# A change to a kernel

A Trainium2 kernel in raw Bass. Each change is traced through the code before it is run; then its result is given, and at the end why.

## The inputs

From the reference program:

~~~python
kernel_name = 'mk_gps_d2_gnn_r8_571f91'
~~~

The reference program's inputs, by name, type and shape:

~~~text
x: float32 [6250, 256]
src: int32 [206250]
dst: int32 [206250]
L0_gnn_Wq: float32 [256, 256]
L0_gnn_bq: float32 [256]
L0_gnn_Wk: float32 [256, 256]
L0_gnn_bk: float32 [256]
L0_gnn_Wv: float32 [256, 256]
L0_gnn_bv: float32 [256]
L0_gnn_Wo: float32 [256, 256]
L0_gnn_bo: float32 [256]
L0_mix_W_qkv: float32 [256, 768]
L0_mix_b_qkv: float32 [768]
L0_mix_W_out: float32 [256, 256]
L0_mix_b_out: float32 [256]
L0_ffn_W1: float32 [256, 1024]
L0_ffn_b1: float32 [1024]
L0_ffn_Wg: float32 [1024, 8]
L0_ffn_bg: float32 [8]
L0_ffn_Wd: float32 [8, 1024, 256]
L0_ffn_bd: float32 [8, 256]
L1_gnn_W_left: float32 [512, 256]
L1_gnn_b_left: float32 [256]
L1_gnn_W_right: float32 [256, 256]
L1_mix_Wq: float32 [256, 256]
L1_mix_bq: float32 [256]
L1_mix_Wk: float32 [256, 256]
L1_mix_bk: float32 [256]
L1_mix_Wv: float32 [256, 256]
L1_mix_bv: float32 [256]
L1_mix_Wfc: float32 [256, 256]
L1_mix_bfc: float32 [256]
L1_ffn_W_gat: float32 [256, 16]
L1_ffn_att_src: float32 [4, 4]
L1_ffn_att_dst: float32 [4, 4]
L1_ffn_b_gat: float32 [16]
L1_ffn_ln_gamma: float32 [16]
L1_ffn_ln_beta: float32 [16]
L1_ffn_W1: float32 [4, 256, 512]
L1_ffn_b1: float32 [4, 512]
L1_ffn_W2: float32 [4, 512, 256]
L1_ffn_b2: float32 [4, 256]
L1_ffn_edge_index: int32 [2, 131072]
~~~

## The kernel

This version passes the check below. Parts that the changes do not touch are left out, as marked.

~~~python
from contextlib import ExitStack
import numpy as np
import concourse.bass as bass
from concourse import mybir
ALU = mybir.AluOpType
ACT = mybir.ActivationFunctionType
F32 = mybir.dt.float32
BF16 = mybir.dt.bfloat16
I32 = mybir.dt.int32
AX = mybir.AxisListType
P = 128
N = 6250
C = 256
NT = 50
# ... lines 15 to 25 left out
def after_dma(eng, sem, t, per=1):
    wait_reg(eng, sem, (t + 1 + PRIME) * (16 * per))
def loaded(eng, sem, t, s, per=1, slots=2):
    wait_reg(eng, sem, (t - s) * (16 * per // slots) + 16 * per)
class Chain:
    def __init__(self, eng, sem, per):
        self.eng, self.sem, self.per = eng, sem, per
# ... lines 33 to 66 left out
def semaphores(nc, c, before="", after=""):
    held = []
    def sem(name):
        held.append(nc.alloc_semaphore(before + name + after))
        return held[-1]
# ... lines 72 to 80 left out
def row_of(ap):
    return ap.rearrange("(a n) -> a n", a=1)
def prime(sp, sems, dma_sems=()):
# ... lines 84 to 93 left out
        sem = semaphores(nc, c)
# ... lines 95 to 141 left out
BLK = 13
LA = 1612
NBA = LA // BLK
HEADS = 8
DK = C // HEADS
NSUP = 806
STEP = 2 * P
NSTEP = 856
SC = 7
NSP = SC * P
CS = 8
CT = 2 * CS
NCH = NSTEP // CS
TW = 3 * P + 1
D33 = DK + 1
VW = HEADS * D33
KW = C + VW
class LaneLists:
# ... lines 160 to 164 left out
        sb = lambda name, shape, dt=F32: c.enter_context(nc.sbuf_tensor("l_" + name, shape, dt))
# ... lines 166 to 173 left out
        self.same_done, self.kept = sem("l_same_done"), sem("l_kept")
# ... lines 175 to 182 left out
    def keep(self, sp):
        sp.wait_ge(self.in_done, 64)
        sp.wait_ge(self.same_done, 1)
        sp.dma_start(self.k.SRCL, self.k.srci[:]).then_inc(self.kept, 16)
        sp.dma_start(self.k.SAMEL, self.k.same[:]).then_inc(self.kept, 16)
        sp.wait_ge(self.kept, 32)
# ... lines 189 to 191 left out
    def dve_start(self, dve):
        k, dstf = self.k, self.dstf
        link = self.link = Chain(dve, self.dve_done, None)
# ... lines 195 to 202 left out
        dve.tensor_tensor(k.same[:, 1:LA], dstf[:, 1:LA], dstf[:, 0:LA - 1], ALU.is_equal).then_inc(self.same_done, 1)
# ... lines 204 to 225 left out
def project_nodes(nc, k, w):
    W3 = 6 * C
    with ExitStack() as c:
        sb = lambda name, shape, dt=F32: c.enter_context(nc.sbuf_tensor(name, shape, dt))
        sem = semaphores(nc, c)
# ... lines 231 to 268 left out
        q2_done, acc_done = sem("q2_done"), sem("acc_done")
# ... lines 270 to 273 left out
        tiles = [var_ready, rstd_ready, xn_done, xT_ps, xT_sb, proj_done, evac_done, mean_done, sq_done,
# ... lines 275 to 301 left out
        def _(sp):
# ... lines 303 to 307 left out
            for tile, src, o, n in [(braw, w["L0_gnn_bq"], 0, C), (braw, w["L0_gnn_bk"], C, C), (braw, w["L0_gnn_bv"], 2 * C, C),
                                    (bcat, w["L0_mix_b_qkv"], 3 * C, 3 * C)]:
                sp.dma_start(tile[:, o:o + n], src.partition_broadcast(P)).then_inc(w_in, 16)
# ... lines 311 to 339 left out
        def _(dve):
# ... lines 341 to 388 left out
            dve.tensor_copy(bcat[:, 0:3 * C].rearrange("p (g h d) -> p g h d", g=3, h=HEADS), by_head(braw[:])).then_inc(w_turned, 1)
# ... lines 390 to 398 left out
            dve.tensor_scalar(cn[:], cr[:], 1e-12, float(np.sqrt(N)), ALU.max, ALU.mult).then_inc(fin, 1)
# ... lines 400 to 406 left out
        def _(act):
            step = Chain(act, act_step, 2)
            def head(t, s):
                after(act, xT_ps, t)
                after(act, proj_done, t - 1)
                act.activation(xT[:], psT[:], ACT.Copy).then_inc(xT_sb, 1)
# ... lines 413 to 426 left out
        def _(pe):
# ... lines 428 to 442 left out
            def tail(t, s, fill):
# ... lines 444 to 451 left out
                last.then_inc(acc_done, 1)
# ... lines 453 to 464 left out
def rank_nodes(nc, k, cnt, nt, length, start, pos_i, inc_i, tag):
    with ExitStack() as c:
        sb = lambda name, shape, dt=F32: c.enter_context(nc.sbuf_tensor(name + tag, shape, dt))
        sem = semaphores(nc, c, after=tag)
# ... lines 469 to 473 left out
        psA = c.enter_context(nc.psum_tensor("psA" + tag, [P, 512], F32))
        psB = c.enter_context(nc.psum_tensor("psB" + tag, [P, 512], F32))
        summed, step = sem("summed"), sem("rank_step")
# ... lines 477 to 505 left out
def at(eng, sem, c, per, i):
    v = c * per + i + 1
    if not isinstance(v, int) or v > 0:
        wait_reg(eng, sem, v)
def plan_steps(nc, k, w):
    with ExitStack() as c:
        sb = lambda name, shape, dt=F32: c.enter_context(nc.sbuf_tensor("p_" + name, shape, dt))
        sem = semaphores(nc, c, before="p_")
# ... lines 514 to 521 left out
        a_i, bsc_i = sb("a_i", [P, SC], I32), sb("bsc_i", [P, SC], I32)
        bsr, first = sb("bsr", [1, NSP]), sb("first", [1, NSP])
        ls, ld = sb("ls", [P, SC, STEP], I32), sb("ld", [P, SC, STEP], I32)
        lsf, ldf, rel = (sb(x, [P, SC, STEP]) for x in ("lsf", "ldf", "rel"))
# ... lines 526 to 528 left out
        flg = sb("flg", [P, SC, 2, 4])
        turned = sb("turned", [P, NSP, 2])
        turned_i = sb("turned_i", [P, NSP, 2], I32)
        psA = c.enter_context(nc.psum_tensor("p_psA", [P, 512], F32))
# ... lines 533 to 540 stand in the diff
        TT = 2 * NSP
        def on_steps(ap):
            return ap.rearrange("(c p) -> p c", p=P)
        def on_tiles(ap):
            return ap.rearrange("(c p g) -> p c g", p=P, g=2)
        @block.sync
        def _(sp):
# ... lines 548 to 550 left out
            sp.dma_start(row_of(k.SRCP[EA:NSUP * STEP]), pad[:, 0, :]).then_inc(copied, 16)
            sp.dma_start(row_of(k.DSTP[EA:NSUP * STEP]), pad[:, 1, :]).then_inc(copied, 16)
            sp.dma_start(row_of(k.DLAST[0:1]), none[:]).then_inc(ends_out, 16)
            sp.dma_start(row_of(k.DFIRST[TT:TT + 1]), none[:]).then_inc(ends_out, 16)
            sp.wait_ge(b_done, 2)
            sp.dma_start(on_steps(k.STEPB), bsc[:], allow_slow_non_contiguous=True).then_inc(steps_out, 16)
            sp.dma_start(on_steps(k.STEPI), bsc_i[:], allow_slow_non_contiguous=True).then_inc(steps_out, 16)
            sp.wait_ge(steps_out, 32)
            sp.dma_start(bsr[:], row_of(k.STEPB)).then_inc(steps_in, 16)
            sp.dma_start(k.step_i[:], row_of(k.STEPI)).then_inc(steps_in, 16)
            sp.wait_ge(ends_done, 2)
            sp.dma_start(on_tiles(k.DFIRST[0:TT]), df[:], allow_slow_non_contiguous=True).then_inc(ends_out, 16)
            sp.dma_start(on_tiles(k.DLAST[1:TT + 1]), dz[:], allow_slow_non_contiguous=True).then_inc(ends_out, 16)
# ... lines 564 to 571 stand in the diff
            sp.wait_ge(flags_done, 1)
            sp.dma_start(k.FLG.rearrange("(c p g) f -> p c (g f)", p=P, g=2), flg[:].rearrange("p c g f -> p c (g f)")).then_inc(kept, 16)
# ... lines 574 to 580 stand in the diff
            pool.memset(pad[:, 1, :], N).then_inc(padded, 1)
            pool.memset(none[:], -7.0).then_inc(padded, 1)
            pool.iota(sidx_i[:], [[P, SC]], 0, 1).then_inc(padded, 1)
            pool.memset(T3[:, :, 0:1], -BIG).then_inc(padded, 1)
# ... lines 585 to 587 left out
            for lst, tab in ((ld, k.DSTP), (ls, k.SRCP)):
                for j in range(SC):
                    pool.indirect_dma_start(lst[:, j, :], None, tab.rearrange("(a b) -> a b", b=STEP),
                                            bass.IndirectOffsetOnAxis(ap=a_i[:, j:j + 1], axis=0)).then_inc(gathered, 16)
        @block.tensor
        def _(pe):
            pe.matmul(psA[:, 0:NT], k.ones[:], k.cnt[:], start=True, stop=True).then_inc(summed, 1)
            for r in range(2):
                pe.wait_ge(lists_done, 1 + 2 * r)
                if r:
                    pe.wait_ge(turn_sb, 1)
                for i in range(2 * SC):
                    table = rel if r == 0 else lsf
# ... lines 601 to 603 left out
        def _(dve):
# ... lines 605 to 624 left out
            link(dve.tensor_tensor(cmp[:], sidx[:].unsqueeze(2).to_broadcast([P, SC, NT]),
                                   TI[:].unsqueeze(1).to_broadcast([P, SC, NT]), ALU.is_ge))
            link(dve.tensor_reduce(bs[:], cmp[:], AX.X, ALU.add))
            link(dve.tensor_tensor(cmp[:], cmp[:], dl[:].unsqueeze(1).to_broadcast([P, SC, NT]), ALU.mult))
            link(dve.tensor_reduce(xs[:], cmp[:], AX.X, ALU.add))
            link(dve.tensor_tensor(a[:], sidx[:], xs[:], ALU.subtract))
            dve.tensor_scalar(a_i[:], a[:], float(NSUP - 1), None, ALU.min).then_inc(a_done, 1)
            dve.tensor_scalar(bsc[:], bs[:], float(NT - 1), None, ALU.min).then_inc(b_done, 1)
            dve.wait_ge(b_done, 1)
# ... lines 634 to 641 stand in the diff
            dve.tensor_copy(df[:].rearrange("p c g -> p (c g)"), d[:, :, 0]).then_inc(ends_done, 1)
            dve.tensor_copy(dz[:].rearrange("p c g -> p (c g)"), d[:, :, P - 1]).then_inc(ends_done, 1)
            for j in range(SC):
                last = dve.tensor_scalar(rel[:, j, :], ldf[:, j, :], b128[:, j:j + 1], None, ALU.subtract)
            last.then_inc(lists_done, 1)
            dve.wait_ge(lists_done, 1)
# ... lines 648 to 651 left out
            dve.tensor_scalar(T3[:, :, P + 1:TW], T3[:, :, P + 1:TW], -BIG, None, ALU.mult).then_inc(lists_done, 1)
            dve.tensor_copy(lsf[:], ls[:]).then_inc(lists_done, 1)
# ... lines 654 to 664 left out
            dve.tensor_scalar(flg[:, :, :, 3], both[:], -1.0, None, ALU.add).then_inc(flags_done, 1)
# ... lines 666 to 674 left out
def window_masks(nc, k):
    with ExitStack() as c:
        sb = lambda name, shape, dt=F32: c.enter_context(nc.sbuf_tensor("wm_" + name, shape, dt))
        sem = semaphores(nc, c, before="wm_")
# ... lines 679 to 681 left out
        made, step = sem("made"), sem("step")
        block = c.enter_context(nc.Block())
        @block.gpsimd
        def _(pool):
            pool.iota(col_i[:], [[1, P]], 0, 0).then_inc(made, 1)
            pool.iota(part_i[:], [[1, 1]], 0, 1).then_inc(made, 1)
        @block.vector
        def _(dve):
            link = Chain(dve, step, None)
            link.start_once()
            dve.wait_ge(made, 2)
            link(dve.tensor_scalar(low_i[:], part_i[:], HEADS - 1, None, ALU.bitwise_and))
            link(dve.tensor_scalar(part_i[:], part_i[:], 3, None, ALU.logical_shift_right))
            link(dve.tensor_scalar(col_i[:], col_i[:], HEADS - 1, None, ALU.bitwise_and))
            link(dve.tensor_copy(low[:], low_i[:]))
            link(dve.tensor_copy(high[:], part_i[:]))
            link(dve.tensor_copy(colh[:], col_i[:]))
            link(dve.tensor_scalar(k.selh[:], k.iota[:, 0:HEADS], low[:, 0:1], None, ALU.is_equal))
            link(dve.tensor_scalar(k.maskj[:], k.iota[:, 0:CT], high[:, 0:1], None, ALU.is_equal))
            link(dve.tensor_scalar(k.selT[:], colh[0:HEADS, :], k.part[0:HEADS, 0:1], None, ALU.is_equal))
# ... lines 702 to 708 stand in the diff
        kv = sb("kv", [P, 2, CT, KW])
        oht = sb("oht", [P, 2, CT * P])
        oh = k.hold[:, 0:2 * CT * P].rearrange("p (s t n) -> p s t n", s=2, t=CT)
        t3 = k.hold[:, 2 * CT * P:2 * CT * P + 2 * TW].rearrange("p (s f) -> p s f", s=2)
# ... lines 713 to 719 stand in the diff
        R, E = (sb(n, [P, P]) for n in ("R", "E"))
        rhs1 = sb("rhs1", [P, 2, CT])
        xs, ys, rhs2 = sb("xs", [HEADS, CT + 1]), sb("ys", [HEADS, CT + 1]), sb("rhs2", [HEADS, 2, CT])
        junk, inr = sb("junk", [P, 2, CT]), sb("inr", [P, 2])
        fd, fx, gm, ohrow = sb("fd", [HEADS, 1]), sb("fx", [HEADS, 1]), sb("gm", [HEADS, HEADS]), sb("ohrow", [HEADS, P])
        psQ = c.enter_context(nc.psum_tensor("e_psQ", [P, 2, 4, C], F32))
        psA = c.enter_context(nc.psum_tensor("e_psA", [P, 2, 512], F32))
        psX = c.enter_context(nc.psum_tensor("e_psX", [P, 512], F32))
# ... lines 728 to 742 stand in the diff
        def chunks(eng, body):
            body(0, 0)
            body(1, 1)
            with eng.Fori(1, (NCH - 3) // 2) as j:
# ... lines 747 to 749 left out
                body(i, i % 2)
        def first_of(i):
            return isinstance(i, int) and i == 0
        def last_of(i):
# ... lines 754 to 763 stand in the diff
            def ahead(i, s):
                at(sp, q_ps, i - 2, 4, 3)
                sp.dma_start(oht[:, s, :], k.REL.rearrange("s e -> (s e)")[bass.ds(i * CT * P, CT * P)].partition_broadcast(P))\
# ... lines 767 to 781 stand in the diff
            def body(i, s):
                if inside(i + 2):
                    ahead(i + 2, s)
                if inside(i + 1):
                    behind(i + 1, 1 - s)
# ... lines 787 to 792 stand in the diff
                loaded(pool, idx_in[s], i, s)
                for g in range(4):
                    at(pool, agg_ps, i - 2, CS, 2 * g + 1)
                    for t in range(4 * g, 4 * g + 4):
                        pool.indirect_dma_start(kv[:, s, t, :], None, k.KV,
                                                bass.IndirectOffsetOnAxis(ap=idx[:, s, t:t + 1], axis=0)).then_inc(kv_in[s][g], 16)
# ... lines 799 to 833 stand in the diff
                                     acc[:, bass.ds(b[t // 2 % 4] + 1, 1), 0:C].rearrange("p a n -> p (a n)"), start=True, stop=True)
                last.then_inc(q_ps, 1)
            def turn_scores(i):
# ... lines 837 to 853 stand in the diff
                expand(0, 0, g, b)
            turn_scores(0)
            b = windows(mybir.EngineType.PE, CS, 4)
            expand(1, 1, 0, b)
            expand(1, 1, 1, b)
            def body(i, s):
                more = inside(i + 1)
# ... lines 861 to 877 stand in the diff
                at(pe, pv_done, i - 1, 4, 3)
                pe.transpose(psP[:, 0:P], E[:], k.ident[:]).then_inc(p_ps, 1)
                if inside(i + 2):
                    b = windows(mybir.EngineType.PE, i * CS + 2 * CS, 4)
                    expand(i + 2, s, 0, b)
# ... lines 883 to 896 stand in the diff
            dve.memset(xs[:], -BIG).then_inc(set_done, 1)
            dve.memset(ys[:], -BIG).then_inc(set_done, 1)
            dve.wait_ge(set_done, 2)
            link = Chain(dve, x_step, LINKS)
            def score(i, s, g):
                tiles = slice(4 * g, 4 * g + 4)
                loaded(dve, kv_in[s][g], i, s, per=4)
                at(dve, q_ps, i, 4, g)
                dve.tensor_tensor(kv[:, s, tiles, 0:C], psQ[:, g % 2], kv[:, s, tiles, 0:C], ALU.mult).then_inc(mul_done, 1)
                at(dve, mul_done, i, 4, g)
                dve.tensor_reduce(S[:, tiles, :], kv[:, s, tiles, 0:C].rearrange("p t (h d) -> p t h d", h=HEADS), AX.X, ALU.add)\
                    .then_inc(s_done, 1)
            def scans(i, s):
# ... lines 910 to 913 left out
                dve.tensor_tensor(rhs1[:], k.maskj[:].unsqueeze(1).to_broadcast([P, 2, CT]),
                                  FL[:, P - 1:P + 1].unsqueeze(2).to_broadcast([P, 2, CT]), ALU.mult).then_inc(x1_done, 1)
            def carries(i, s):
# ... lines 917 to 921 left out
                dve.tensor_tensor(rhs2[:, 1, :], ys[:, 1:CT + 1], flg[:, s, 1:CT + 1, 0], ALU.add).then_inc(x2_done, 1)
# ... lines 923 to 939 left out
            def weigh(i, s, g):
                tiles = slice(4 * g, 4 * g + 4)
                v = kv[:, s, tiles, C:KW].rearrange("p t (h d) -> p t h d", h=HEADS)
                if g == 0:
                    at(dve, p_ps, i, 1, 0)
                p = psP[:, 4 * g * HEADS:(4 * g + 4) * HEADS].rearrange("p (t h) -> p t h", h=HEADS)\
                    .unsqueeze(3).to_broadcast([P, 4, HEADS, D33])
                dve.tensor_tensor(v, p, v, ALU.mult).then_inc(pv_done, 1)
            def correct(i, b):
                at(dve, fac_ps, i, 1, 0)
# ... lines 950 to 991 stand in the diff
                weigh(i, s, 0)
                correct(i, b)
# ... lines 994 to 1007 stand in the diff
    with ExitStack() as c:
        sb = lambda name, shape, dt=F32: c.enter_context(nc.sbuf_tensor(name + tag, shape, dt))
        sem = semaphores(nc, c, after=tag)
# ... lines 1011 to 1017 left out
        ends_in, step, exp_done, spread, turned, joined, stored, pool_set = (sem("j_" + n) for n in (
# ... lines 1019 to 1023 left out
        def _(sp):
            sp.dma_start(ends[:], table.rearrange("(p i) f -> p i f", i=length)[:, length - 1, :]).then_inc(ends_in, 16)
# ... lines 1026 to 1037 left out
        def _(dve):
            link = Chain(dve, step, None)
            link.start_once()
            dve.tensor_scalar(diag[:], k.ident[:], last_node, None, ALU.mult).then_inc(diag_done, 1)
# ... lines 1042 to 1046 left out
            for h in range(heads):
                if H:
                    m = D1 * H + h
                    dve.tensor_scalar(diag[:], k.ident[:], ends[:, m:m + 1], None, ALU.mult).then_inc(diag_done, 1)
# ... lines 1051 to 1055 left out
                    dve.wait_ge(exp_done, h + 1)
# ... lines 1057 to 1067 left out
        def _(act):
            if H:
                for h in range(H):
                    act.wait_ge(x_done, h + 1)
                    act.activation(X[:], X[:], ACT.Exp, scale=scale).then_inc(exp_done, 1)
        @block.tensor
        def _(pe):
            pe.wait_ge(diag_done, 1)
            pe.matmul(ps[:, 0:P], k.ones[:], diag[:], start=True, stop=True).then_inc(spread, 1)
            for h in range(heads):
                if H:
                    pe.wait_ge(diag_done, h + 2)
                    pe.matmul(ps[:, 0:P], k.ones[:], diag[:], start=True, stop=True).then_inc(spread, 1)
                pe.wait_ge(wm_done, h + 1)
                pe.transpose(psW[:, 0:P], X[:], k.ident[:]).then_inc(turned, 1)
# ... lines 1083 to 1088 left out
TG = EG // P
HG = 64
LG = EG // P + HG
HE = 4
SB = 8
class GatCount:
# ... lines 1095 to 1098 left out
        sb = lambda name, shape, dt=F32: c.enter_context(nc.sbuf_tensor("c_" + name, shape, dt))
# ... lines 1100 to 1127 left out
    def dve_start(self, dve):
        k, nat, nat_i, tmp_i = self.k, self.nat, self.nat_i, self.tmp_i
        link = self.link = Chain(dve, self.setup, None)
        link.start_once()
        dve.wait_ge(self.nat_in, 32)
        dve.tensor_scalar(nat[:, 0, :], nat_i[:, 0, :], float(N - 1), None, ALU.min).then_inc(self.nat_done, 1)
# ... lines 1134 to 1153 left out
def attention_output(nc, k, w):
    with ExitStack() as c:
        sb = lambda name, shape, dt=F32: c.enter_context(nc.sbuf_tensor("b_" + name, shape, dt))
        sem = semaphores(nc, c, before="b_")
        wo, wout = sb("wo", [P, KC, C]), sb("wout", [P, KC, C])
        bias, bias2 = sb("bias", [P, C]), sb("bias2", [P, C])
# ... lines 1160 to 1169 left out
        step, z_done, att_done, ps_T, sb_T, ps_O, xb_done, out_done = (sem(n) for n in (
            "step", "z_done", "att_done", "ps_T", "sb_T", "ps_O", "xb_done", "out_done"))
        count = GatCount(nc, k, w, c, sem)
# ... lines 1173 to 1175 left out
        def _(sp):
# ... lines 1177 to 1180 left out
            sp.dma_start(bias[:], w["L0_mix_b_out"].partition_broadcast(P)).then_inc(w_in, 16)
            sp.dma_start(bias2[:], w["L0_gnn_bo"].partition_broadcast(P)).then_inc(w_in, 16)
# ... lines 1183 to 1194 left out
        def _(dve):
            link = Chain(dve, step, None)
            link.start_once()
            def attend(t, s):
# ... lines 1199 to 1201 left out
                dve.tensor_tensor(att[:, s, :].rearrange("p (d h) -> p h d", h=HEADS), v, r, ALU.mult).then_inc(att_done, 1)
            def finish(t, s, first=False):
# ... lines 1204 to 1207 left out
                dve.tensor_tensor(xo[:, s, :], xt[:, s, :], bias[:], ALU.add).then_inc(xb_done, 1)
# ... lines 1209 to 1233 left out
        def _(act):
            def body(t, s):
                after(act, ps_T, t)
                after(act, ps_O, t - 2)
                act.activation(aT[:, s], psT[:, 0:6], ACT.Copy).then_inc(sb_T, 1)
# ... lines 1239 to 1267 left out
        sb = lambda name, shape, dt=F32: c.enter_context(nc.sbuf_tensor("o_" + name, shape, dt))
# ... lines 1269 to 1271 left out
        self.oht = sb("oht", [P, 2, SB, P])
# ... lines 1273 to 1316 left out
        link = Chain(dve, self.setup, None)
# ... lines 1318 to 1411 left out
GT = 5
# ... lines 1413 to 1417 left out
def routed_ffn(nc, k, w, second, x_in_dram, x_out_dram):
    EX = 4 if second else 8
# ... lines 1420 to 1422 left out
    with ExitStack() as c:
        sb = lambda name, shape, dt=F32: c.enter_context(nc.sbuf_tensor(name + tag, shape, dt))
        sem = semaphores(nc, c, after=tag)
# ... lines 1426 to 1436 left out
        if not second:
            wg, bg = sb("wg", [P, MH, EX]), sb("bg", [P, EX])
            L, X8, oh, cand = (sb(n, [P, GT, EX]) for n in ("L", "X8", "oh", "cand"))
# ... lines 1440 to 1534 left out
        def _(dve):
# ... lines 1536 to 1580 left out
            def body(g, s, more):
# ... lines 1582 to 1586 left out
                for i in range(GT):
                    acc = xg[:, s, i, :]
# ... lines 1589 to 1616 left out
        def _(act):
            act.wait_ge(w_in, 16 * (16 if second else 20))
            def body(g, s, more):
# ... lines 1620 to 1625 left out
                for m in range(MH):
                    if sort and m in breaks:
                        sort.act_step(act, *slot(g, breaks.index(m)))
                    for h in range(2):
                        after_step(act, hp_done, g, HS, 2 * m + h)
                        act.activation(H[:, m, h * HALF:(h + 1) * HALF], psH[:, h, 0:HALF], ACT.Gelu,
                                       bias=b1[:, m:m + 1]).then_inc(h_done, 1)
# ... lines 1633 to 1694 left out
def normed_nodes(nc, k, w):
    CA = C + 1
    with ExitStack() as c:
        sb = lambda name, shape, dt=F32: c.enter_context(nc.sbuf_tensor("n_" + name, shape, dt))
        sem = semaphores(nc, c, before="n_")
# ... lines 1700 to 1706 left out
        set_done, var_ready, rstd_ready, xn_done, xm_done, acc_done, stored, ln_step, fin = (sem(n) for n in (
# ... lines 1708 to 1778 left out
def fold_second_layer(nc, k, w):
    CA = C + 1
    with ExitStack() as c:
        sb = lambda name, shape, dt=F32: c.enter_context(nc.sbuf_tensor("g_" + name, shape, dt))
        sem = semaphores(nc, c, before="g_")
# ... lines 1784 to 1799 left out
        w_in, iota_done, step, turned, turned_sb, mm, mm_sb = (sem(n) for n in (
# ... lines 1801 to 1893 left out
SLE = 4
def edge_sums(nc, k):
    with ExitStack() as c:
        sb = lambda name, shape, dt=F32: c.enter_context(nc.sbuf_tensor("s_" + name, shape, dt))
        sem = semaphores(nc, c, before="s_")
        idx = sb("idx", [P, SLE, BLK], I32)
# ... lines 1900 to 1902 left out
        idx_in = [sem(f"idx_in{s}") for s in range(SLE)]
        x_in = [sem(f"x_in{s}") for s in range(SLE)]
        stored = [sem(f"stored{s}") for s in range(SLE)]
        step, sums_done, set_done, carried = sem("step"), sem("sums_done"), sem("set_done"), sem("carried")
# ... lines 1907 to 1964 left out
def second_layer_nodes(nc, k, w):
    with ExitStack() as c:
        sb = lambda name, shape, dt=F32: c.enter_context(nc.sbuf_tensor("m_" + name, shape, dt))
        sem = semaphores(nc, c, before="m_")
        idx = sb("idx", [P, 2, 2], I32)
# ... lines 1970 to 1987 left out
        stored_x, stored_g, ln_step, step = sem("stored_x"), sem("stored_g"), sem("ln_step"), sem("step")
# ... lines 1989 to 2007 left out
        def _(pool):
            def gather(t, s):
                after(pool, idx_done, t)
                after(pool, hn_done, t - 2)
                for i, tab in enumerate((k.PS, k.INS)):
                    pool.indirect_dma_start(r[:, s, i, :], None, tab,
                                            bass.IndirectOffsetOnAxis(ap=idx[:, s, i:i + 1], axis=0)).then_inc(r_in[s], 16)
# ... lines 2015 to 2019 left out
        def _(dve):
# ... lines 2021 to 2026 left out
            def index(t, s):
# ... lines 2028 to 2030 left out
                dve.tensor_copy(idx[:, s, 1:2], k.inc_i[:, bass.ds(t, 1)]).then_inc(idx_done, 1)
            def body(t, s):
# ... lines 2033 to 2037 left out
                dve.tensor_scalar(hn[:], rsum[:], rc[:, bass.ds(t, 1)], None, ALU.mult).then_inc(hn_done, 1)
# ... lines 2039 to 2066 left out
        def _(act):
            def body(t, s):
                after(act, ps_T, t)
                after(act, ps_O, t - 1)
                act.activation(hT[:], psT[:], ACT.Copy).then_inc(sb_T, 1)
                after(act, ps_U, t)
                after(act, ps_G, t - 1)
                act.activation(yT[:], psU[:], ACT.Copy).then_inc(sb_U, 1)
# ... lines 2075 to 2103 left out
def gat_edges(nc, k):
    GB = 16
    R = 24
    with ExitStack() as c:
        sb = lambda name, shape, dt=F32: c.enter_context(nc.sbuf_tensor("t_" + name, shape, dt))
        sem = semaphores(nc, c, before="t_")
# ... lines 2110 to 2113 left out
        same, bias = sb("same", [P, LG]), sb("bias", [P, LG])
        gn = sb("gn", [P, NT, R])
        gr = sb("gr", [P, 2, GB, R])
        idx = sb("idx", [P, 2, GB], I32)
        first_f, first_i, g0 = sb("first_f", [P, 1]), sb("first_i", [P, 1], I32), sb("g0", [P, R])
        sd_in, gn_in, zeroed, zero_st, placed, z_in, first_done, g0_in, moved, idx_done, step, e_done, x_done, p_done, stored = (
            sem(n) for n in ("sd_in", "gn_in", "zeroed", "zero_st", "placed", "z_in", "first_done", "g0_in", "moved",
# ... lines 2121 to 2126 left out
        def _(sp):
# ... lines 2128 to 2130 left out
            sp.wait_ge(zeroed, 1)
# ... lines 2132 to 2139 left out
        def _(pool):
            pool.memset(z[:], 0.0).then_inc(zeroed, 1)
# ... lines 2142 to 2146 left out
            pool.wait_ge(first_done, 1)
            pool.indirect_dma_start(g0[:], None, k.G, bass.IndirectOffsetOnAxis(ap=first_i[:], axis=0)).then_inc(g0_in, 16)
            def gather(b, s):
                after(pool, idx_done, b)
                after(pool, moved, b - 2)
                for j in range(GB):
                    pool.indirect_dma_start(gr[:, s, j, :], None, k.G,
                                            bass.IndirectOffsetOnAxis(ap=idx[:, s, j:j + 1], axis=0)).then_inc(g_in[s], 16)
            ring(pool, gather, n=nb)
        @block.vector
        def _(dve):
# ... lines 2158 to 2167 left out
            dve.tensor_copy(first_i[:], first_f[:]).then_inc(first_done, 1)
            def index(b, s):
                dve.tensor_copy(idx[:, s, :], sd[:, bass.ds(b * GB, GB), 0]).then_inc(idx_done, 1)
            def move(b, s):
                loaded(dve, g_in[s], b, s, per=GB)
                dve.tensor_copy(g[:, bass.ds(b * GB, GB), :], gr[:, s]).then_inc(moved, 1)
# ... lines 2174 to 2215 left out
def gat_gates(nc, k, w):
    R = 24
    with ExitStack() as c:
        sb = lambda name, shape, dt=F32: c.enter_context(nc.sbuf_tensor("h_" + name, shape, dt))
        sem = semaphores(nc, c, before="h_")
# ... lines 2221 to 2231 left out
        v_in, r_in, step, d_done, d_exp, var_done, rstd_done, x_done, x_exp = (sem(n) for n in (
# ... lines 2233 to 2235 left out
        def _(sp):
            for i, n in enumerate(("L1_ffn_b_gat", "L1_ffn_ln_gamma", "L1_ffn_ln_beta")):
                sp.dma_start(vec[:, i, :], w[n].partition_broadcast(P)).then_inc(v_in, 16)
# ... lines 2239 to 2310 left out
def program(nc, w, out, scratch):
    k = Core()
    with ExitStack() as c:
        sb = lambda name, shape, dt=F32: c.enter_context(nc.sbuf_tensor(name, shape, dt))
        k.ident, k.ones = sb("ident", [P, P]), sb("ones", [P, P])
# ... lines 2316 to 2327 left out
        k.STEPB, k.STEPI, k.FIRST = scratch("STEPB", [NSP]), scratch("STEPI", [NSP], I32), scratch("FIRST", [NSP])
        k.DLAST, k.DFIRST = scratch("DLAST", [2 * NSP + 1]), scratch("DFIRST", [2 * NSP + 1])
        k.SRCL, k.SAMEL = scratch("SRCL", [P, LA], I32), scratch("SAMEL", [P, LA])
        k.first, k.last = sb("first", [P, 1]), sb("last", [P, 1])
# ... lines 2332 to 2343 left out
        k.SD, k.ZD = scratch("SD", [P * LG, 2], I32), scratch("ZD", [P * LG, HE])
        k.PG, k.ING = scratch("PG", [P * LG, 24]), scratch("ING", [P + 1, 24])
        constants(nc, k, w["x"])
        with ExitStack() as ca:
            lane = lambda name, dt: ca.enter_context(nc.sbuf_tensor(name, [P, LA], dt))
            k.srci, k.dsti, k.same = lane("srci", I32), lane("dsti", I32), lane("same", F32)
            project_nodes(nc, k, w)
            rank_nodes(nc, k, k.cnt[:], NT, LA, k.start[:], k.pos_i[:], k.inc_i[:], "_a")
        with ExitStack() as cg:
            k.hold = cg.enter_context(nc.sbuf_tensor("hold", [P, 5 * TG], F32))
# ... lines 2354 to 2362 stand in the diff
                    window_masks(nc, k)
                    edge_attention(nc, k, w)
                attention_output(nc, k, w)
            rank_nodes(nc, k, k.cnt2[:], HG, LG, k.start2[:], k.pos2_i[:], k.inc2_i[:], "_g")
            routed_ffn(nc, k, w, False, k.X1, k.X2)
        with ExitStack() as ca:
            lane = lambda name, dt: ca.enter_context(nc.sbuf_tensor(name, [P, LA], dt))
            k.srci, k.same = lane("srci2", I32), lane("same2", F32)
# ... lines 2371 to 2397 left out
~~~

## The check

Each version is built for the chip and then run in the instruction-level simulator with its race detector on. The run must end, and the outputs must be finite and agree with the reference within bounds. A version can fail by a data race, a semaphore race, a deadlock, NaN or inf, wrong values, a read of memory that it has not written, or a refusal by the build. The simulator fills memory that was never written with NaN and refuses most reads of bytes that still belong to an earlier tile. The race detector takes semaphore waits and drains, with what follows from them, as order. Queue order serves between TensorE's matmuls and transposes, except in the row-tile case below; on another engine it does not order a compute instruction's write after an earlier compute instruction's read, whatever the distance. It also counts as data races, when nothing orders them, two engines on one PSUM bank and 32-partition quadrant, reads included; two matmuls from different row tiles of one tiling mode into one bank and quadrant; and two Pool instructions in which different Q7 cores both read or both write the same 16 partitions, the cores being counted from each operand's start partition. A wait on an engine's compute instruction covers its earlier compute instructions. Most reads of SBUF or PSUM bytes last written under another tensor's name are refused, padding included.

## Change 1, to the kernel above

~~~diff
--- before.py
+++ after.py
@@ -533,8 +533,8 @@
         psS = c.enter_context(nc.psum_tensor("p_psS", [P, 4, 4, P], F32))
         padded, copied, summed, step, a_done, b_done = (sem(x) for x in (
             "padded", "copied", "summed", "step", "a_done", "b_done"))
-        gathered, steps_out, steps_in, first_done, lists_done, ends_done = (sem(x) for x in (
-            "gathered", "steps_out", "steps_in", "first_done", "lists_done", "ends_done"))
+        gathered, steps_out, steps_in, lists_done, ends_done = (sem(x) for x in (
+            "gathered", "steps_out", "steps_in", "lists_done", "ends_done"))
         ends_out, ends_in, flags_done, turn_ps, turn_sb, kept = (sem(x) for x in (
             "ends_out", "ends_in", "flags_done", "turn_ps", "turn_sb", "kept"))
         block = c.enter_context(nc.Block())
@@ -564,8 +564,6 @@
             sp.wait_ge(ends_out, 64)
             sp.dma_start(pl[:], on_tiles(k.DLAST[0:TT]), allow_slow_non_contiguous=True).then_inc(ends_in, 16)
             sp.dma_start(nf[:], on_tiles(k.DFIRST[1:TT + 1]), allow_slow_non_contiguous=True).then_inc(ends_in, 16)
-            sp.wait_ge(first_done, 2)
-            sp.dma_start(row_of(k.FIRST), first[:]).then_inc(kept, 16)
             sp.wait_ge(lists_done, 2)
             sp.dma_start(k.REL.rearrange("(c p) e -> p c e", p=P), rel[:]).then_inc(kept, 16)
             sp.dma_start(k.T3D.rearrange("(c p g) f -> p c (g f)", p=P, g=2), T3[:].rearrange("p (c g) f -> p c (g f)", g=2)).then_inc(kept, 16)
@@ -574,7 +572,7 @@
             sp.wait_ge(turn_sb, 2)
             sp.dma_start(k.SRCI, turned_i[:].rearrange("p s g -> p (s g)")).then_inc(kept, 16)
             sp.dma_start(k.RELT, turned[:].rearrange("p s g -> p (s g)")).then_inc(kept, 16)
-            sp.wait_ge(kept, 16 * 6)
+            sp.wait_ge(kept, 16 * 5)
         @block.gpsimd
         def _(pool):
             pool.memset(pad[:, 0, :], 0).then_inc(padded, 1)
@@ -634,8 +632,10 @@
             dve.tensor_copy(bsc_i[:], bsc[:]).then_inc(b_done, 1)
             link(dve.tensor_scalar(b128[:], bs[:], float(P), None, ALU.mult))
             dve.wait_ge(steps_in, 32)
-            dve.memset(first[:, 0:1], 0.0).then_inc(first_done, 1)
-            dve.tensor_tensor(first[:, 1:NSP], bsr[:, 1:NSP], bsr[:, 0:NSP - 1], ALU.is_equal).then_inc(first_done, 1)
+            dve.memset(first[:, 0:1], 0.0)
+            link(dve.tensor_tensor(first[:, 1:NSP], bsr[:, 1:NSP], bsr[:, 0:NSP - 1], ALU.is_equal))
+            link(dve.scalar_tensor_tensor(out=first[:], in0=bsr[:], scalar=float(-NT - 1), in1=first[:], op0=ALU.add, op1=ALU.mult))
+            link(dve.tensor_scalar(k.step_r[:], first[:], float(NT + 1), None, ALU.add))
             dve.wait_ge(gathered, 16 * 2 * SC)
             link(dve.tensor_copy(ldf[:], ld[:]))
             d = ldf[:].rearrange("p c (g e) -> p (c g) e", e=P)
@@ -702,7 +702,7 @@
             link(dve.tensor_scalar(k.negpart[:], k.part[:], -1.0, None, ALU.mult))
 def edge_attention(nc, k, w):
     scale = float(DK) ** -0.5
-    LINKS = 11
+    LINKS = 10
     with ExitStack() as c:
         sb = lambda name, shape, dt=F32: c.enter_context(nc.sbuf_tensor("e_" + name, shape, dt))
         sem = semaphores(nc, c, before="e_")
@@ -713,7 +713,6 @@
         flg = sb("flg", [HEADS, 2, CT + 1, 4])
         idx = sb("idx", [P, 2, CT], I32)
         relt = sb("relt", [P, 2, CT])
-        first = sb("first", [P, 2, CS])
         S = sb("S", [P, CT, HEADS])
         FL = sb("FL", [P, 2 * P])
         F, L = FL[:, 0:P], FL[:, P:2 * P]
@@ -728,15 +727,15 @@
         psP = c.enter_context(nc.psum_tensor("e_psP", [P, 512], F32))
         ST, M1, M2, FAC = psX[:, 0:P], psX[0:HEADS, P:P + 2 * CT], psX[:, 2 * P:2 * P + 2 * CT], psX[:, 3 * P:3 * P + HEADS]
         set_done, table_in, q_in, zeroed = sem("set_done"), sem("table_in"), sem("q_in"), sem("zeroed")
-        rel_in, t3_in, flg_in, idx_in, relt_in, first_in = ([sem(f"{n}_in{s}") for s in range(2)] for n in (
-            "rel", "t3", "flg", "idx", "relt", "first"))
+        rel_in, t3_in, flg_in, idx_in, relt_in = ([sem(f"{n}_in{s}") for s in range(2)] for n in (
+            "rel", "t3", "flg", "idx", "relt"))
         kv_in = [[sem(f"kv_in{s}_{g}") for g in range(4)] for s in range(2)]
         q_ps, st_ps, m1_ps, m2_ps, p_ps, fac_ps, agg_ps = (sem(n) for n in (
             "q_ps", "st_ps", "m1_ps", "m2_ps", "p_ps", "fac_ps", "agg_ps"))
         mul_done, s_done, x1_done, x2_done, x3_done, g_done, pv_done, acc_done = (sem(n) for n in (
             "mul_done", "s_done", "x1_done", "x2_done", "x3_done", "g_done", "pv_done", "acc_done"))
-        exp_done, oht_done, oh_done, oht_abs, oh_abs = (sem(n) for n in (
-            "exp_done", "oht_done", "oh_done", "oht_abs", "oh_abs"))
+        exp_done, oht_done, oh_done, oht_abs, oh_abs, fac_done = (sem(n) for n in (
+            "exp_done", "oht_done", "oh_done", "oht_abs", "oh_abs", "fac_done"))
         x_step = sem("x_step")
         block = c.enter_context(nc.Block())
         acc = k.QA
@@ -754,10 +753,10 @@
             return isinstance(i, int) and i == NCH - 1
         def inside(i):
             return not isinstance(i, int) or i < NCH
-        def windows(engine, first, n):
+        def windows(engine, first, n, table=k.step_i):
             return nc.values_load_multi_w_load_instructions(
-                k.step_i[0:1, bass.ds(first, n)], engines=[engine], min_val=0, max_val=NT - 1,
-                skip_runtime_bounds_check_because="the table holds the window of each step, made as min(count, NT - 1)")[1]
+                table[0:1, bass.ds(first, n)], engines=[engine], min_val=0, max_val=NT + 1 if table is k.step_r else NT - 1,
+                skip_runtime_bounds_check_because="the tables hold the window of each step, min(count, NT - 1), or NT + 1")[1]
         @block.sync
         def _(sp):
             sp.dma_start(acc[:, 1:NT + 1, 0:C], k.Q.rearrange("(t p) c -> p t c", p=P)).then_inc(q_in, 16)
@@ -767,15 +766,13 @@
                     .then_inc(rel_in[s], 16)
                 at(sp, s_done, i - 2, 4, 3)
                 sp.dma_start(idx[:, s, :], k.SRCI[:, bass.ds(i * CT, CT)]).then_inc(idx_in[s], 16)
-                at(sp, oh_done, i - 2, 1, 0)
+                at(sp, oh_done, i - 2, 2, 1)
                 sp.dma_start(relt[:, s, :], k.RELT[:, bass.ds(i * CT, CT)]).then_inc(relt_in[s], 16)
             def behind(i, s):
                 at(sp, x3_done, i - 2, 1, 0)
                 sp.dma_start(t3[:, s, :], k.T3D[bass.ds(i * CT, CT), :].unsqueeze(1).to_broadcast([CT, HEADS, TW])).then_inc(t3_in[s], 16)
                 sp.dma_start(flg[:, s].rearrange("p t f -> p (t f)"),
                              k.FLG.rearrange("t f -> (t f)")[bass.ds(i * CT * 4, (CT + 1) * 4)].partition_broadcast(HEADS)).then_inc(flg_in[s], 16)
-                at(sp, acc_done, i - 2, CS, CS - 1)
-                sp.dma_start(first[:, s, :], k.FIRST[bass.ds(i * CS, CS)].partition_broadcast(P)).then_inc(first_in[s], 16)
             ahead(0, 0)
             ahead(1, 1)
             behind(0, 0)
@@ -787,6 +784,7 @@
             chunks(sp, body)
         @block.gpsimd
         def _(pool):
+            pool.memset(acc[:, NT + 1, :], 0.0).then_inc(zeroed, 1)
             pool.memset(acc[:, 0, :], 0.0).then_inc(zeroed, 1)
             pool.memset(acc[:, 1:NT + 1, C:VW], 0.0).then_inc(zeroed, 1)
             def gather(i, s):
@@ -799,35 +797,88 @@
             chunks(pool, gather)
         @block.scalar
         def _(act):
-            def mask_nodes(i, s):
-                loaded(act, rel_in[s], i, s)
-                act.activation(oht[:, s, :], oht[:, s, :], ACT.Abs, bias=k.negpart[:, 0:1]).then_inc(oht_abs, 1)
-                at(act, oht_abs, i, 1, 0)
-                act.activation(oht[:, s, :], oht[:, s, :], ACT.Relu, bias=k.ones[:, 0:1], scale=-1.0).then_inc(oht_done, 1)
-            def mask_edges(i, s):
-                loaded(act, relt_in[s], i, s)
-                at(act, agg_ps, i - 2, CS, CS - 1)
-                for t in range(CT):
+            HT = CT * P // 2
+            def far_nodes(i, s, h):
+                if h == 0:
+                    loaded(act, rel_in[s], i, s)
+                o = oht[:, s, h * HT:(h + 1) * HT]
+                act.activation(o, o, ACT.Abs, bias=k.negpart[:, 0:1]).then_inc(oht_abs, 1)
+            def mask_nodes(i, s, h):
+                at(act, oht_abs, i, 2, h)
+                o = oht[:, s, h * HT:(h + 1) * HT]
+                act.activation(o, o, ACT.Relu, bias=k.ones[:, 0:1], scale=-1.0).then_inc(oht_done, 1)
+            def far_edges(i, s, tiles):
+                if tiles[0] == 0:
+                    loaded(act, relt_in[s], i, s)
+                    at(act, agg_ps, i - 2, CS, CS // 2 - 1)
+                if tiles[0] == CT // 2:
+                    at(act, agg_ps, i - 2, CS, CS - 1)
+                for t in tiles:
                     last = act.activation(oh[:, s, t, :], k.iota[:], ACT.Abs, bias=relt[:, s, t:t + 1])
-                last.then_inc(oh_abs, 1)
-                at(act, oh_abs, i, 1, 0)
-                act.activation(oh[:, s], oh[:, s], ACT.Relu, bias=k.ones[:, 0:1], scale=-1.0).then_inc(oh_done, 1)
-            mask_nodes(0, 0)
-            mask_edges(0, 0)
-            mask_nodes(1, 1)
+                if tiles[-1] % (CT // 2) == CT // 2 - 1:
+                    last.then_inc(oh_abs, 1)
+            def mask_edges(i, s, h):
+                at(act, oh_abs, i, 2, h)
+                o = oh[:, s, h * CS:(h + 1) * CS]
+                act.activation(o, o, ACT.Relu, bias=k.ones[:, 0:1], scale=-1.0).then_inc(oh_done, 1)
+            def keep(i, u, b):
+                at(act, agg_ps, i, CS, u)
+                act.activation(acc[:, bass.ds(b[u], 1), :].rearrange("p a n -> p (a n)"), psA[:, u % 2, 0:VW], ACT.Copy)\
+                    .then_inc(acc_done, 1)
+            for i in range(2):
+                for h in range(2):
+                    far_nodes(i, i, h)
+                for h in range(2):
+                    mask_nodes(i, i, h)
+                if i == 0:
+                    far_edges(0, 0, range(0, CT // 2))
+                    far_edges(0, 0, range(CT // 2, CT))
+                    for h in range(2):
+                        mask_edges(0, 0, h)
             def body(i, s):
-                if inside(i + 2):
-                    mask_nodes(i + 2, s)
+                more, most, old = inside(i + 1), inside(i + 2), not first_of(i)
+                if old:
+                    b = windows(mybir.EngineType.Activation, i * CS - CS, CS + 4)
+                    before, b = b[0:CS], b[CS:]
+                else:
+                    b = windows(mybir.EngineType.Activation, 0, 4)
+                for h in range(2):
+                    if old:
+                        keep(i - 1, 2 + h, before)
+                    if most:
+                        far_nodes(i + 2, s, h)
+                for h in range(2):
+                    if old:
+                        keep(i - 1, 4 + h, before)
+                    if most:
+                        mask_nodes(i + 2, s, h)
+                if more:
+                    far_edges(i + 1, 1 - s, range(0, 3))
+                for h in range(2):
+                    if old:
+                        keep(i - 1, 6 + h, before)
+                    if more:
+                        far_edges(i + 1, 1 - s, range(3 + 2 * h, 5 + 2 * h))
                 at(act, x3_done, i, 1, 0)
                 act.activation(E[:], R[:], ACT.Exp, scale=scale)
                 act.activation(fx[:], fd[:], ACT.Exp, scale=scale).then_inc(exp_done, 1)
-                if inside(i + 1):
-                    mask_edges(i + 1, 1 - s)
+                if more:
+                    far_edges(i + 1, 1 - s, range(7, 8))
+                    far_edges(i + 1, 1 - s, range(8, CT))
+                for h in range(2):
+                    keep(i, h, b)
+                    if more:
+                        mask_edges(i + 1, 1 - s, h)
+                if last_of(i):
+                    b = windows(mybir.EngineType.Activation, i * CS, CS)
+                    for u in range(2, CS):
+                        keep(i, u, b)
+                    at(act, acc_done, i, CS, CS - 1)
             chunks(act, body)
         @block.tensor
         def _(pe):
             def expand(i, s, g, b):
-                at(pe, oht_done, i, 1, 0)
+                at(pe, oht_done, i, 2, g // 2)
                 at(pe, mul_done, i, 4, g - 2)
                 for t in range(4 * g, 4 * g + 4):
                     last = pe.matmul(psQ[:, g % 2, t % 4, :], oht[:, s, t * P:(t + 1) * P],
@@ -837,17 +888,21 @@
                 at(pe, s_done, i, 4, 3)
                 at(pe, x3_done, i - 1, 1, 0)
                 pe.transpose(ST, S[:].rearrange("p t h -> p (t h)"), k.ident[:]).then_inc(st_ps, 1)
-            def sums(i, s, g):
+            def sums(i, s, g, r):
                 at(pe, pv_done, i, 4, g)
-                if g == 0:
-                    at(pe, oh_done, i, 1, 0)
+                if g % 2 == 0:
+                    at(pe, oh_done, i, 2, g // 2)
                 for u in (2 * g, 2 * g + 1):
                     at(pe, acc_done, i, CS, u - 2)
                     pe.matmul(psA[:, u % 2, 0:VW], oh[:, s, 2 * u, :], kv[:, s, 2 * u, C:KW], start=True, stop=False)
-                    pe.matmul(psA[:, u % 2, 0:VW], oh[:, s, 2 * u + 1, :], kv[:, s, 2 * u + 1, C:KW], start=False, stop=True)\
-                        .then_inc(agg_ps, 1)
+                    pe.matmul(psA[:, u % 2, 0:VW], oh[:, s, 2 * u + 1, :], kv[:, s, 2 * u + 1, C:KW], start=False, stop=False)
+                    at(pe, acc_done, i, CS, u - 1)
+                    if u == 0:
+                        at(pe, fac_done, i, 1, 0)
+                    pe.matmul(psA[:, u % 2, 0:VW], k.ident[:], acc[:, bass.ds(r[u % 4], 1), :].rearrange("p a n -> p (a n)"),
+                              start=False, stop=True).then_inc(agg_ps, 1)
             pe.wait_ge(q_in, 16)
-            pe.wait_ge(zeroed, 2)
+            pe.wait_ge(zeroed, 3)
             for g in range(4):
                 if g % 2 == 0:
                     b = windows(mybir.EngineType.PE, 2 * g, 4)
@@ -861,17 +916,18 @@
                 if more:
                     b = windows(mybir.EngineType.PE, i * CS + CS + 4, 4)
                 if not first_of(i):
-                    sums(i - 1, 1 - s, 1)
+                    sums(i - 1, 1 - s, 1, windows(mybir.EngineType.PE, i * CS - CS, 4, k.step_r))
                 at(pe, x1_done, i, 1, 0)
                 pe.matmul(M1, k.selh[:], rhs1[:].rearrange("p a t -> p (a t)"), start=True, stop=True).then_inc(m1_ps, 1)
                 if not first_of(i):
-                    sums(i - 1, 1 - s, 2)
+                    r = windows(mybir.EngineType.PE, i * CS - CS + 4, 4, k.step_r)
+                    sums(i - 1, 1 - s, 2, r)
                 if more:
                     expand(i + 1, 1 - s, 2, b)
                 at(pe, x2_done, i, 1, 0)
                 pe.matmul(M2, k.selT[:], rhs2[:].rearrange("p a t -> p (a t)"), start=True, stop=True).then_inc(m2_ps, 1)
                 if not first_of(i):
-                    sums(i - 1, 1 - s, 3)
+                    sums(i - 1, 1 - s, 3, r)
                 if more:
                     expand(i + 1, 1 - s, 3, b)
                 at(pe, exp_done, i, 1, 0)
@@ -883,14 +939,14 @@
                 at(pe, g_done, i, 1, 0)
                 pe.matmul(FAC, k.ones[0:1, :], k.ones[0:1, 0:HEADS], start=True, stop=False)
                 pe.matmul(FAC, ohrow[:], gm[:], start=False, stop=True).then_inc(fac_ps, 1)
-                sums(i, s, 0)
+                sums(i, s, 0, windows(mybir.EngineType.PE, i * CS, 4, k.step_r))
                 if more:
                     turn_scores(i + 1)
                 if inside(i + 2):
                     expand(i + 2, s, 1, b)
                 if last_of(i):
                     for g in range(1, 4):
-                        sums(i, s, g)
+                        sums(i, s, g, windows(mybir.EngineType.PE, i * CS + g // 2 * 4, 4, k.step_r))
             chunks(pe, body)
         @block.vector
         def _(dve):
@@ -950,42 +1006,24 @@
                 if not isinstance(i, int) or i:
                     at(dve, acc_done, i - 1, CS, CS - 1)
                 row = acc[:, bass.ds(b[0], 1), :].rearrange("p a (h d) -> p (a h) d", h=HEADS)
-                link(dve.tensor_tensor(row, row, FAC.unsqueeze(2).to_broadcast([P, HEADS, D33]), ALU.mult))
-            def add(i, s, g, b):
-                if g == 0:
-                    loaded(dve, first_in[s], i, s)
-                for u in (2 * g, 2 * g + 1):
-                    row = acc[:, bass.ds(b[u], 1), :].rearrange("p a n -> p (a n)")
-                    at(dve, agg_ps, i, CS, u)
-                    at(dve, acc_done, i, CS, u - 1)
-                    dve.scalar_tensor_tensor(out=row, in0=row, scalar=first[:, s, u:u + 1], in1=psA[:, u % 2, 0:VW],
-                                             op0=ALU.mult, op1=ALU.add).then_inc(acc_done, 1)
+                dve.tensor_tensor(row, row, FAC.unsqueeze(2).to_broadcast([P, HEADS, D33]), ALU.mult).then_inc(fac_done, 1)
             for g in range(4):
                 score(0, 0, g)
             def body(i, s):
                 link.start(i)
                 more, old = inside(i + 1), not first_of(i)
-                if old:
-                    b = windows(mybir.EngineType.DVE, i * CS - CS, 2 * CS)
-                    before, b = b[0:CS], b[CS:]
-                else:
-                    b = windows(mybir.EngineType.DVE, 0, CS)
+                b = windows(mybir.EngineType.DVE, i * CS, 1)
                 if old:
                     weigh(i - 1, 1 - s, 2)
                 scans(i, s)
-                if old:
-                    add(i - 1, 1 - s, 1, before)
                 if more:
                     score(i + 1, 1 - s, 0)
                 carries(i, s)
                 if old:
                     weigh(i - 1, 1 - s, 3)
-                    add(i - 1, 1 - s, 2, before)
                 if more:
                     score(i + 1, 1 - s, 1)
                 maxima(i, s)
-                if old:
-                    add(i - 1, 1 - s, 3, before)
                 if more:
                     score(i + 1, 1 - s, 2)
                 rescale(i)
@@ -994,14 +1032,10 @@
                 weigh(i, s, 1)
                 if more:
                     score(i + 1, 1 - s, 3)
-                add(i, s, 0, b)
                 link.end()
                 if last_of(i):
-                    for g in range(1, 4):
-                        if g > 1:
-                            weigh(i, s, g)
-                        add(i, s, g, b)
-                    at(dve, acc_done, i, CS, CS - 1)
+                    weigh(i, s, 2)
+                    weigh(i, s, 3)
             chunks(dve, body)
 def join_lanes(nc, k, table, length, last_node, first_node, H, D1, scale, incoming, tag):
     W = (D1 + 1) * H if H else D1
@@ -2354,9 +2388,9 @@
             k.lo, k.hi, k.dcol = (k.hold[:, i * TG:(i + 1) * TG] for i in range(3))
             k.pair = k.hold[:, 3 * TG:5 * TG].bitcast(I32).rearrange("p (t i) -> p t i", i=2)
             with ExitStack() as ce:
-                k.QA = ce.enter_context(nc.sbuf_tensor("QA", [P, NT + 1, VW], F32))
+                k.QA = ce.enter_context(nc.sbuf_tensor("QA", [P, NT + 2, VW], F32))
                 with ExitStack() as cw:
-                    k.step_i = cw.enter_context(nc.sbuf_tensor("step_i", [1, NSP], I32))
+                    k.step_i, k.step_r = (cw.enter_context(nc.sbuf_tensor(n, [1, NSP], I32)) for n in ("step_i", "step_r"))
                     k.selh, k.maskj, k.selT, k.negpart = (cw.enter_context(nc.sbuf_tensor(n, s, F32)) for n, s in (
                         ("selh", [P, HEADS]), ("maskj", [P, CT]), ("selT", [HEADS, P]), ("negpart", [P, 1])))
                     plan_steps(nc, k, w)
~~~

### Trace

1. Hunks in order.
- plan_steps loses `first_done`, the FIRST store and one `kept` unit (6 to 5).
- The DVE there builds `first`, then `k.step_r`.
- LINKS goes 11 to 10. SBUF `first` and `first_in` go, and `fac_done` comes.
- `windows` takes a table.
- SP waits `oh_done` at two per chunk and drops the `first` load.
- Pool zeroes row NT+1, so `zeroed` reaches 3.
- ACT splits its masks in halves and gains `keep` (psA to acc).
- PE adds an identity matmul to each psA group.
- DVE loses `add`, and `correct` increments `fac_done`.
- QA gets NT+2 rows, and `step_r` is allocated.

2. Values of `step_r`. `first` is 1 where a step has the window of the step before, and column 0 is 0. Then (bsr - 51) * first + 51 gives bsr for a repeat and 51 otherwise. Step 0 gets 51. bsr is at most 49, and 51 is the last of 52 rows. The clamped tail compares 49 with 49, as the old FIRST did.

3. Is the memset of `first[:, 0:1]`, now without an increment, ordered before the scalar_tensor_tensor that reads it? The tensor_tensor after it on DVE goes through `link`, and a wait on it covers earlier DVE work. The Chain body is left out; its other uses (reduce, then read) need the wait before the next link. In-place operands match element by element. `kept` is now REL, T3D, FLG, SRCI, RELT: five, as waited for.

4. Who writes row 51? `pool.memset(acc[:, NT + 1, :], 0.0)`. The Q load covers rows 1 to 50 and the third memset covers rows 1 to 50 from column C, so nothing overlaps. PE waits `zeroed` 3 before any read; DVE reaches row 0 only behind `fac_ps`, ACT only behind `agg_ps`.

5. Identity matmul, chunk 0. At u=0, `acc_done` targets are -1 and 0 (skipped), `fac_done` 1 is waited for, and r[0]=51 adds zeros. At u=1, PE waits `acc_done` 1, then reads row r[1], which keep(0,0) wrote. At u=2, the bank needs `acc_done` 1 and the row needs 2. For chunk 5, u=0, the targets are 39 (bank) and 40 (keep(4,7)), then `fac_done` 6. Windows: g=0,1 load four entries from the chunk's base, and g=2,3 from base+4, indexed by u%4. The last body uses `g // 2 * 4`, giving 0,4,4. All match.

6. PSUM. Each group is start=True, then two with start=False in one bank; the neighbour group uses the other bank and expands use psQ, so no foreign start clears the bits. ACT reads bank u%2 after `agg_ps` u, and PE reuses it after `acc_done` u. No two engines meet in a bank. The Trainium skill says TensorE writes land in issue order, which fits the accumulation.

7. Can keep overwrite Q still needed? Row b holds the Q of window b-1. All expands of chunk i precede sums(i) on PE, and keep(i,u) waits `agg_ps`. Expands of later chunks read rows b+1, above the row written. Two keeps on one row are ordered because PE waited for `acc_done` u before posting u+1. This suspicion does not stand.

8. `correct` on DVE: row b[0] is written after `fac_ps` i and after `acc_done` (i-1,7). PE's earlier reads of that row are before `fac_ps`. Its removed link wait also protected FAC in psX: the next PE write there is turn_scores(i+1), waiting for `s_done` (i+1,3), a later DVE instruction, which covers `correct`. One link removed agrees with LINKS 10.

9. ACT halves. `oht_abs`, `oht_done`, `oh_abs`, `oh_done` each get two per chunk. far_edges ranges are 0-3, 3-5, 5-7, 7-8, 8-16; only ends 7 and 15 satisfy `tiles[-1] % 8 == 7`, so two increments. Tiles 0-7 wait for `agg_ps` (i-2,3), whose sums read exactly tiles 0-7, and tiles 8-15 wait for (i-2,7). expand uses half g//2, where HT=1024 is eight tiles. The relt reload waits for the second `oh_done`, behind every Abs.

10. Deadlock, middle body i. ACT keep(i-1,2) needs PE sums(i-1,1), which needs keeps 0 and 1 from the previous ACT body. far_nodes(i+2) needs rel, issued after `q_ps` (i,3), posted in PE body i-1. PE's u=5 needs keep 4, after far_nodes only. keep 6 needs sums 3, after `x2_done` and weigh 3, both before DVE's `x3_done`. Then come Exp, p_ps and expand(i+2,0), whose mask_nodes is already past. fac, `correct`, sums(i,0), then keep(i,0), in which nothing waits backwards.

11. Ends of the loop. Chunk 106: ACT loads entries 840 to 851, then 848 to 855, inside 896. DVE weighs groups 2 and 3 in its tail; PE sums 2 and 3 use them; ACT keeps 2 to 7 and waits for `acc_done` 856. Chunk 0 takes the not-old branch on every engine.

12. Removed DVE waits on `agg_ps`: kv reuse is guarded by Pool's own `agg_ps` wait, then `kv_in`. The E rewrite follows `x3_done` i, issued after DVE had waited for `p_ps` i-1; the fx rewrite follows the same `x3_done`, issued after DVE's link waits of body i, on compute instructions later than rescale(i-1).

13. Legality and space. ACT may read PSUM and write SBUF; the identity operands are fp32 in SBUF. Growth is 1056 + 3584 bytes per partition; the full total cannot be formed. Register demand on PE rises, and the allocator is not printed.

14. Weighing: the riskiest new access is PE reading row r[u] right after ACT writes it, closed by `at(pe, acc_done, i, CS, u - 1)` with `fac_done` for u=0. No fault was found; what remains is register or space limits. The forecast is a pass.

Verdict before the run: it passes the check (chance of passing: 87 in 100).

### Result

The version passed the check. It also gave the right result on a Trainium2 chip.

## Why change 1 passed

A near version deadlocked:

~~~text
DeadlockException: Deadlock detected!
simulate(): machine quiescent with 12 timeline(s) still parked — deadlock:
  Core 0: ACT waits for an instruction of its own.
  The program has branches, so an instruction said to be still to come may never run.
  Core 0: ACT is stuck at I-2375 (Activation, kernel.py:820): e_oh_abs (Sem141) is 1 and must be >= 2. ACT I-2410 (Activation, kernel.py:814) would add 1, but comes 19 instructions after this wait, on the same engine; 11 more instructions would add to it.
[cut]
~~~

From that version to this one:

~~~diff
--- before.py
+++ after.py
@@ -786,4 +786,5 @@
         def _(pool):
             pool.memset(acc[:, NT + 1, :], 0.0).then_inc(zeroed, 1)
+            pool.memset(acc[:, 0, :], 0.0).then_inc(zeroed, 1)
             pool.memset(acc[:, 1:NT + 1, C:VW], 0.0).then_inc(zeroed, 1)
             def gather(i, s):
@@ -810,4 +811,6 @@
                 if tiles[0] == 0:
                     loaded(act, relt_in[s], i, s)
+                    at(act, agg_ps, i - 2, CS, CS // 2 - 1)
+                if tiles[0] == CT // 2:
                     at(act, agg_ps, i - 2, CS, CS - 1)
                 for t in tiles:
@@ -829,5 +832,6 @@
                     mask_nodes(i, i, h)
                 if i == 0:
-                    far_edges(0, 0, range(CT))
+                    far_edges(0, 0, range(0, CT // 2))
+                    far_edges(0, 0, range(CT // 2, CT))
                     for h in range(2):
                         mask_edges(0, 0, h)
@@ -899,5 +903,5 @@
                               start=False, stop=True).then_inc(agg_ps, 1)
             pe.wait_ge(q_in, 16)
-            pe.wait_ge(zeroed, 2)
+            pe.wait_ge(zeroed, 3)
             for g in range(4):
                 if g % 2 == 0:
~~~

The `oh_abs` increment in `far_edges` depends on how the tiles are split. It fires only if `tiles[-1] % (CT // 2) == CT // 2 - 1`. With `CT` = 16 that means a call must end at tile 7 or at tile 15. `mask_edges` waits at two per chunk: for chunk 0 that is 1 for half 0 and 2 for half 1.

The prologue calls `range(0, CT // 2)` and `range(CT // 2, CT)`. They end at 7 and 15, so `oh_abs` reaches 2. Body calls end at 2, 4, 6, 7 and 15, which again gives two increments per chunk.

The near version called `far_edges(0, 0, range(CT))` once. Only its last tile, 15, passed the test, so `oh_abs` stayed at 1. The message says `e_oh_abs` is 1 and must be at least 2. It names ACT itself as the later incrementer, 19 instructions on, on the same engine. The stuck wait is `at(act, oh_abs, i, 2, h)` with h = 1. ACT could not pass it to reach the body. The rule comes from the code's counts and the message.

The other new risk is the accumulator row. `at(pe, acc_done, i, CS, u - 1)` makes the identity matmul wait for the preceding `keep`, and `fac_done` covers u = 0 against `correct`.

The trace in hindsight. The forecast was right. Step 9 decided the `oh_abs` risk, but it listed only the body's ranges; the prologue's, ending at 7 and 15, were not written out.

Step 5 is false in "reads row r[1], which keep(0,0) wrote": that holds only if step 1 repeats step 0's window; otherwise r[1] is 51, the zero row.

Step 13 is false in "Growth is 1056 + 3584": the removed `first` in `edge_attention` gives back 2 * 8 * 4 = 64 bytes, so the net is 4576.

Step 3 rested on the left-out Chain body. Step 13 left the space total and registers open. The passing build and simulator run settle those doubts for this version, and the chip gave the right result.

To carry over. When a change splits a loop into ranges and increments only at certain last indices, list every call's range, the prologue's included, and compare the increments per chunk with what each wait expects.
